# A change to a kernel

A Trainium2 kernel in raw Bass. Each change is traced through the code before it is run; then its result is given, and at the end why.

## The inputs

From the reference program:

~~~python
kernel_name = 'mk_conv_preact_d2_conv_nchw256_r2_3f93f1'
~~~

The reference program's inputs, by name, type and shape:

~~~text
x: float32 [2, 128, 32, 32]
L0_conv_Wq: float32 [8, 16, 16]
L0_conv_bq: float32 [8, 16]
L0_conv_Wk: float32 [8, 16, 16]
L0_conv_bk: float32 [8, 16]
L0_conv_Wv: float32 [8, 16, 16]
L0_conv_bv: float32 [8, 16]
L0_conv_Wp: float32 [8, 16, 16]
L0_conv_bp: float32 [8, 16]
L1_conv_conv_w: float32 [128, 1, 7, 7]
L1_conv_conv_b: float32 [128]
L1_conv_ln_g: float32 [128]
L1_conv_ln_b: float32 [128]
L1_conv_w1: float32 [128, 512]
L1_conv_b1: float32 [512]
L1_conv_w2: float32 [512, 128]
L1_conv_b2: float32 [128]
~~~

## The kernel

This version passes the check below. Parts that the changes do not touch are left out, as marked.

~~~python
from contextlib import ExitStack
import concourse.bass as bass
from concourse import mybir
F32 = mybir.dt.float32
BF16 = mybir.dt.bfloat16
F32R = mybir.dt.float32r
ACT = mybir.ActivationFunctionType
ALU = mybir.AluOpType
AX = mybir.AxisListType
P = 128
B = 2
HEADS, D = 8, 16
SIDE = 32
N = SIDE * SIDE
T = B * HEADS
NT = N // P
HALF = N // 2
PARTS = 2
TERMS = 3
STACK = TERMS * D
ROWS = STACK + PARTS
# ... lines 22 to 25 left out
SCALE = float(D) ** -0.5
VW = 32
PR = 4
KS = 7
PAD = KS // 2
WIDE = SIDE + 2 * PAD
PADDED = WIDE * WIDE
SHIFTS = 4
CG = P // SHIFTS
GROUPS = P // CG
SPAN = 2
# ... lines 37 to 44 stand in the diff
PIECES = ((0, 0, N), (1, 0, HALF), (1, HALF, N))
OUTPUTS = PIECES[:-1] + ((1, HALF, HALF + N // 4), (1, HALF + N // 4, N))
SPLIT = tuple(max(SIDE // 2, SIDE // 2 + n - 1 - PAD) for n in PE_ROWS)
TOP = tuple(n + PAD for n in SPLIT)
GN_EPS = 1e-5
LN_EPS = 1e-6
(C_GROUP, C_WQ, C_WK) = range(0, 3 * P, P)
(V_BQ, V_BK, V_BP, V_CB, V_G, V_B, V_B2, V_B1) = range(3 * P, 3 * P + 8)
C_SOON = V_B1 + FC
# ... lines 54 to 68 stand in the diff
        t, j = divmod(n, NT)
        uses += [("half", n, c) for c in range(2)]
        if j == TURN_AT:
            uses.append(("turn", t))
# ... lines 73 to 75 left out
def rows_of(t):
    return t // 2 % 2 * GROUP_ROWS
def cell_of(t):
    return (t // 4 * 2 + t % 2) % CELLS * N
# ... lines 80 to 86 stand in the diff
    with ExitStack() as ctx:
        def sb(name, shape, dt=F32):
            return ctx.enter_context(nc.sbuf_tensor(name, shape, dt))
        def sem(name):
            return ctx.enter_context(nc.semaphore(name))
        xs = sb("xs", [P, B, N])
# ... lines 93 to 95 left out
        bout = sb("bout", [P, 1])
# ... lines 97 to 101 left out
        diag = sb("diag", [P, N])
        va = sb("va", [P, T * NT * VW])
        pr = sb("pr", [P, PR, N])
        mx = sb("mx", [P, 2, NT])
        mparts = sb("mparts", [P, 2, PARTS * NT], F32R)
# ... lines 107 to 114 stand in the diff
        xr = sb("xr", [P, GROUPS, PADDED + SHIFTS])
        wt = sb("wt", [P, TAPS, CG])
        gn_tiles = [[sb(f"gn{k}_{n}", [P, m]) for n, m in (("stats", 12), ("chan", 2), ("dev", 1), ("spread", 1),
                                                           ("vareps", 1), ("rstd", 1), ("mean", 1))]
# ... lines 119 to 122 left out
        zeros = sb("zeros", [P, NT])
# ... lines 124 to 130 left out
        ps = ctx.enter_context(nc.psum_tensor("ps", [P, 8, HALF], F32))
# ... lines 132 to 135 left out
        def bank(*use):
            return ps[:, bank_of[use], :]
        def mt_of(s):
# ... lines 139 to 151 stand in the diff
        yn = yc2
        hid = [halves[0].rearrange("p (f n) -> p f n", f=FC), pr]
        fin = [oc[:, b, :] for b in range(B)]
        lower = ps[:, 4:6, :].rearrange("p a n -> p (a n)")
        upper = ps[:, 6:8, :].rearrange("p a n -> p (a n)")
        projected = [sm, [upper, lower]]
        conv_out = sm[0]
        centred = sm[1]
        mlp_out = lower
# ... lines 161 to 171 left out
        ident = w[:, C_ID:C_ID + P]
        centre = w[:, C_CENTRE:C_CENTRE + P]
        group = w[:, C_GROUP:C_GROUP + P]
        ones = w[:, C_ONES:C_ONES + P]
        def vec(c, n=1):
            return w[:, c:c + n]
        def image(tile):
            return tile.rearrange("p (a c) -> p a c", c=SIDE)
        def window(k, tap):
            _, lo, hi = PIECES[k]
            dy, dx = tap // KS, tap % KS
            return xpad[:, 0:PADDED].rearrange("p (a c) -> p a c", c=WIDE)[
                :, lo // SIDE + dy:hi // SIDE + dy, dx:dx + SIDE]
        def weight(tap):
            return w[:, C_CONV + tap:C_CONV + tap + 1]
        made = {}
        def S(name, b=None):
            full = name if b is None else f"{name}_{b}"
            if full not in made:
                made[full] = sem(full)
            return made[full]
# ... lines 193 to 203 left out
        ot_ready = sem("ot_ready")
        rd_ready = sem("rd_ready")
        ot_done = sem("ot_done")
        block = ctx.enter_context(nc.Block())
        def gn_out(n, k):
            where = bank(("mean", "var")[k]) if n == B else mi
            return where[:, GN_AT + 2 * n + k:GN_AT + 2 * n + k + 1]
        def gn_half(v, n, c, source, *arrived):
# ... lines 212 to 217 stand in the diff
        def gn_spread(v, n):
            _, chan, dev, spread, _, _, mean = gn_tiles[n]
            v.wait_ge(S("gn_mean"), n + 1)
            v.wait_ge(S("gn_chan"), n + 1)
            nc.vector.tensor_copy(mean[:, :], gn_out(n, 0)).then_inc(S("gn_mean2"), 1)
            v.wait_ge(S("gn_mean2"), n + 1)
            nc.vector.tensor_tensor(dev[:, :], chan[:, 0:1], mean[:, :], ALU.subtract).then_inc(S("gn_dev"), 1)
            v.wait_ge(S("gn_dev"), n + 1)
            nc.vector.scalar_tensor_tensor(out=spread[:, :], in0=dev[:, :], scalar=dev[:, 0:1], in1=chan[:, 1:2],
                                           op0=ALU.mult, op1=ALU.add).then_inc(S("gn_spread"), 1)
        def gn_vareps(v, n):
            v.wait_ge(S("gn_var"), n + 1)
            nc.vector.tensor_scalar(gn_tiles[n][4][:, :], gn_out(n, 1), GN_EPS, None, ALU.add)\
                .then_inc(S("gn_ve"), 1)
        def gn_apply(v, n, source, dest, done):
            rs, mean = gn_tiles[n][5:7]
            v.wait_ge(S("gn_rstd"), n + 1)
            nc.vector.tensor_scalar(dest, source, mean[:, 0:1], rs[:, 0:1],
                                    ALU.subtract, ALU.mult).then_inc(done, 1)
# ... lines 237 to 240 left out
        def gn_pe_var(t, n):
            t.wait_ge(S("gn_spread"), n + 1)
            nc.tensor.matmul(gn_out(n, 1), group, gn_tiles[n][3][:, :], start=True, stop=True)\
                .then_inc(S("gn_var"), 1)
        def gn_pool(g, n):
            ve, rs = gn_tiles[n][4:6]
            g.wait_ge(S("gn_ve"), n + 1)
            nc.gpsimd.tensor_tensor(rs[:, :], ve[:, :], power[:, 0:1], ALU.pow).then_inc(S("gn_rstd"), 1)
        def stack(queue, i, t, n):
            order, dst = ((Q_ORDER, qs), (K_ORDER, ks))[i]
            queue.wait_ge(S(f"part{i}{n}", t // HEADS), 2 - t // HEADS)
            h = t % HEADS
            for g in range(TERMS):
                if order[g] == n:
# ... lines 255 to 260 stand in the diff
                cols = slice(c * HALF, (c + 1) * HALF)
                sp.dma_start(xs[:, 0, cols], x[0][:, cols]).then_inc(S(f"x_half{c}"), 16)
            sp.dma_start(w[:, 0:C_SOON], wpack[:, 0:C_SOON]).then_inc(S("w_soon"), 16)
            sp.dma_start(xs[:, 1, :], x[1]).then_inc(S("x_1"), 16)
            sp.dma_start(w[:, C_SOON:C_END], wpack[:, C_SOON:C_END]).then_inc(S("w"), 16)
            sp.dma_start(bv[:, :], bvrow.rearrange("a p -> p a")).then_inc(S("bv"), 16)
            for n in range(PARTS):
                stack(sp, 0, 0, n)
            sp.wait_ge(S("part11", 0), 2)
            for n in range(PARTS):
                stack(sp, 0, 1, n)
            sp.wait_ge(S("minus"), 1)
# ... lines 273 to 281 left out
            sp.dma_start(w1s[:, :], w1).then_inc(S("w12"), 16)
            sp.dma_start(w2s[:, :, :], w2.rearrange("(f p) c -> p f c", p=P)).then_inc(S("w12"), 16)
            def row_max(s):
                sp.wait_ge(mt_done, s + 1)
# ... lines 286 to 288 left out
            def next_stack(t):
                if t not in (2, 3, 4, 6):
                    sp.wait_ge(st_ready, 2 * NT * (last_in_cell(t) + 1))
                for n in range(PARTS):
                    stack(sp, 0, t, n)
                    stack(sp, 1, t, n)
            def ends(b, h):
                return ((0, TOP[b] * WIDE), (TOP[b] * WIDE, (SIDE + PE_ROWS[b] - 1) * WIDE))[h]
# ... lines 297 to 330 stand in the diff
            sp.wait_ge(S("out"), 16 * len(OUTPUTS))
        @block.gpsimd
        def _(g):
            nc.gpsimd.memset(power[:, :], -0.5).then_inc(S("power"), 1)
            nc.gpsimd.memset(zeros[:, :], 0.0).then_inc(S("power"), 1)
# ... lines 336 to 338 left out
            nc.gpsimd.memset(va[:, :].rearrange("p (t v) -> p t v", v=VW)[:, :, D:D + 1], 1.0).then_inc(S("va0"), 1)
# ... lines 340 to 344 left out
            def split_max(s):
                r = s % 2
                if s >= 2:
                    g.wait_ge(mt_ready, s - 1)
                g.wait_ge(max_done, NT * s + NT)
                high, low = (mparts[:, r, n * NT:(n + 1) * NT] for n in range(PARTS))
                nc.gpsimd.tensor_copy(high, mx[:, r, :]).then_inc(m_step, 1)
                g.wait_ge(m_step, 2 * s + 1)
                nc.gpsimd.tensor_tensor(low, mx[:, r, :], high, ALU.subtract).then_inc(m_step, 1)
# ... lines 354 to 362 left out
            nc.gpsimd.memset(xpad[:, :], 0.0).then_inc(S("xpad0"), 1)
            nc.gpsimd.tensor_tensor(
                wt[:, :, :], w[:, C_TAPS:C_CONV].rearrange("p (m a) -> p m a", a=1).broadcast_to([P, TAPS, CG]),
                w[:, C_MASK:C_MASK + CG].rearrange("p (a c) -> p a c", a=1).broadcast_to([P, TAPS, CG]),
# ... lines 367 to 372 stand in the diff
                    if k == 0:
                        g.wait_ge(S("xpad", 0), 2)
                        nc.gpsimd.tensor_scalar(image(acc_pool), window(0, tap), weight(tap), 0.0, ALU.mult, ALU.add)\
                            .then_inc(S("pool_tap"), 1)
                    else:
                        g.wait_ge(S("pool_tap"), k)
                        nc.gpsimd.tensor_scalar(image(product), window(0, tap), weight(tap), 0.0, ALU.mult, ALU.add)\
                            .then_inc(S("pool_product"), 1)
                        g.wait_ge(S("pool_product"), k)
                        nc.gpsimd.tensor_tensor(acc_pool, acc_pool, product, ALU.add).then_inc(S("pool_tap"), 1)
            def ln_pow(k):
# ... lines 384 to 400 stand in the diff
            ln_pow(2)
        @block.scalar
        def _(a):
            a.wait_ge(S("power"), 2)
            nc.scalar.activation(loaded[:, :], zeros[:, 0:1], ACT.Exp).then_inc(S("loaded"), 1)
            a.wait_ge(S("w_soon"), 16)
            a.wait_ge(S("va0"), 2)
            def values(b):
                a.wait_ge(S("projv", b), 1)
                for c in range(2):
                    for j in range(4):
                        last = nc.scalar.activation(
# ... lines 413 to 415 left out
                last.then_inc(S("va", b), 1)
# ... lines 417 to 421 left out
            for i in range(2):
                for c in range(2):
                    a.wait_ge(S(f"proj{i}", 0), c + 1)
                    cols = slice(c * HALF, (c + 1) * HALF)
# ... lines 426 to 431 left out
            for i in range(2):
                a.wait_ge(S(f"proj{i}", 1), 2)
# ... lines 434 to 436 left out
                    .then_inc(S(f"copied{i}"), 1)
            copy_max(0)
            values(1)
# ... lines 440 to 446 stand in the diff
                    n = NT * t + j
                    for c in range(2):
                        a.wait_ge(st_ready, 2 * n + c + 1)
                        if c == 0 and n >= PR:
                            a.wait_ge(pv_done, n - PR + 1)
                        nc.scalar.activation(pr[:, n % PR, c * HALF:(c + 1) * HALF], bank("half", n, c), ACT.Exp,
                                             scale=SCALE).then_inc(exp_done, 1)
                    if j == 0 and t:
                        copy_u(t - 1)
                    if j == TURN_AT and t + 1 < T:
                        copy_max(t + 1)
                        if t:
                            copy_turned(t - 1)
                    if j in also:
                        also[j]()
            def copy_turned(t):
# ... lines 463 to 471 stand in the diff
                nc.scalar.activation(sq[b][:, lo:hi], centred[:, lo:hi], ACT.Square).then_inc(S("sq"), 1)
# ... lines 473 to 480 stand in the diff
                b, lo, hi = PIECES[k]
                for f in range(first, end):
                    a.wait_ge(S("hid"), FC * k + f + 1)
                    a.wait_ge(S("b1"), 1)
# ... lines 485 to 494 stand in the diff
            ln_square(2)
            ln_centred(2)
            gelus(1, 2)
            gelus(2)
        @block.vector
        def _(v):
            def low_part(i, c):
                v.wait_ge(S(f"part{i}0", 0), c + 1)
                cols = slice(c * HALF, (c + 1) * HALF)
# ... lines 504 to 524 left out
            nc.vector.tensor_tensor(bout[:, :], mi[:, GN_AT + 4 * B:GN_AT + 4 * B + 1], vec(V_BP), ALU.add)\
                .then_inc(S("bout"), 1)
# ... lines 527 to 531 left out
            def normalise(t):
                r = t % 2
                if t < T - 2:
# ... lines 535 to 546 stand in the diff
                    if j == TURN_AT and t:
                        normalise(t - 1)
                    if j in also:
                        also[j]()
            def residual(c):
                v.wait_ge(S("projp", 0), c + 1)
# ... lines 553 to 559 stand in the diff
                sums = image(acc[b][:, first:end])
                for n in range(lo, DVE_TAPS[b] if hi is None else min(hi, DVE_TAPS[b])):
                    tap = PE_TAPS[b] + n
                    if n == 0:
# ... lines 564 to 586 stand in the diff
            def ln_eps(k):
                v.wait_ge(S("ln_turned"), k + 1)
                nc.vector.tensor_scalar(vareps[:, k, 0:tiles(k)], var_turned(k), LN_EPS, None, ALU.add)\
                    .then_inc(S("ln_ve"), 1)
            def ln_diag(k):
                v.wait_ge(S("ln_rstd"), k + 1)
                if k:
                    v.wait_ge(S("scale"), k)
                nc.vector.tensor_tensor(
# ... lines 596 to 598 left out
                    .then_inc(S("diag"), 1)
            def ln_apply(k):
                b, lo, hi = PIECES[k]
                v.wait_ge(S("scale"), k + 1)
                v.wait_ge(S("yc"), k + 1)
                nc.vector.tensor_tensor(yn[:, b, lo:hi], yc[b][:, lo:hi], scale_out(k)[:, 0:hi - lo], ALU.mult)\
                    .then_inc(S("yn"), 1)
# ... lines 606 to 664 stand in the diff
            ln_copy(2)
            ln_eps(2)
            ln_diag(2)
# ... lines 668 to 671 left out
        def _(t_):
            def project(b, i, lo=0, hi=2):
                t_.wait_ge(S("xn", b), 1)
                if b:
                    t_.wait_ge(*((S("va", 0), 1) if i else (S("bout"), 1)))
                for c in range(lo, hi):
                    last = nc.tensor.matmul(projected[b][i][:, c * HALF:(c + 1) * HALF], vec(C_WQ + i * P, P),
                                            xn[:, b, c * HALF:(c + 1) * HALF], start=True, stop=True)
                    last.then_inc(S(f"proj{i}", b), 1)
# ... lines 681 to 695 left out
            def keep_busy(n):
                for _ in range(n):
                    nc.tensor.matmul(pv, warm[:, 0:P], warm[:, :], start=True, stop=True)
# ... lines 699 to 710 left out
            def scores(k, c):
# ... lines 712 to 718 left out
                last = nc.tensor.matmul(sm[k % 2][:, c * HALF:(c + 1) * HALF],
# ... lines 720 to 722 left out
                if c == 1:
                    last.then_inc(s_ready, 1)
            def free(*use):
# ... lines 726 to 731 left out
                elif kind == "turn":
                    t_.wait_ge(mt_done, min(of[0] + 2, T))
                    if T - 1 > of[0] > 0:
# ... lines 735 to 742 stand in the diff
                    t_.wait_ge(S("gn_mean2"), B + 1)
                elif kind == "var":
                    t_.wait_ge(S("gn_ve"), B + 1)
# ... lines 746 to 756 stand in the diff
                if j == 0 and c == 0:
                    t_.wait_ge(s_mrow[t % 2], 16 * (t // 2 + 1))
                rows = slice(rows_of(t), rows_of(t) + ROWS)
                nc.tensor.matmul(bank("half", n, c), ks[rows, cell_of(t) + j * P:cell_of(t) + (j + 1) * P],
                                 qs[rows, cell_of(t) + c * HALF:cell_of(t) + (c + 1) * HALF],
                                 start=True, stop=True).then_inc(st_ready, 1)
            def times_v(n):
# ... lines 764 to 767 left out
                for q in range(4):
                    last = nc.tensor.matmul(out_v[q * VW:(q + 1) * VW, :], va[:, n * VW:(n + 1) * VW],
                                            pr[:, n % PR, 2 * P * q:2 * P * (q + 1)],
                                            start=(j == 0), stop=(j == NT - 1))
                last.then_inc(pv_done, 1)
# ... lines 773 to 777 left out
            def head(t, also=()):
                for j in range(NT):
                    n = NT * t + j
                    both_scores(n)
# ... lines 782 to 788 stand in the diff
                        finish(*FINISH[t, j])
                    if j % 2 == 0 and n:
                        times_v(n - 2)
                        times_v(n - 1)
                    for at, function, *arguments in also:
                        if at == j:
# ... lines 795 to 807 stand in the diff
                    gn_pe_mean(t_, B)
                elif kind == "var":
                    gn_pe_var(t_, B)
# ... lines 811 to 833 left out
            t_.wait_ge(S("kones"), 32)
            t_.wait_ge(S("va", 1), 1)
            for t in range(T - 2):
# ... lines 837 to 843 stand in the diff
                for m in range(lo, hi):
                    dy, e = m // SPAN, m % SPAN
                    at = (dy + half * SIDE // 2) * WIDE + e * SHIFTS
                    for g in range(GROUPS):
                        rows = xr[:, g, at:at + SIDE // 2 * WIDE].rearrange("p (a c) -> p a c", c=WIDE)
                        last = nc.tensor.matmul(conv_out[g * CG:(g + 1) * CG, half * HALF:(half + 1) * HALF],
                                                wt[:, g * KS * SPAN + m, :], rows[:, :, 0:SIDE],
                                                start=(m == 0), stop=(m == PE_RUNS[b] - 1))
                if hi == PE_RUNS[b]:
                    last.then_inc(S(f"conv{half}", b), 1)
            def first_bias():
                t_.wait_ge(S("w12"), 32)
                t_.wait_ge(max_done, NT * T)
                for f in range(FC):
                    last = nc.tensor.matmul(sm[1][:, f:f + 1], w1s[:, f * P:(f + 1) * P], vec(V_B), start=True, stop=True)
                last.then_inc(S("lnb"), 1)
# ... lines 860 to 886 left out
            def ln_scale(k):
                t_.wait_ge(S("diag"), k + 1)
                t_.wait_ge(*((S("yn"), 2) if k == 2 else (S("yc"), k + 1)))
                for c in range(len(banks(k))):
                    last = nc.tensor.matmul(scale_out(k)[:, c * HALF:(c + 1) * HALF], ones,
                                            diag[:, c * HALF:(c + 1) * HALF], start=True, stop=True)
                last.then_inc(S("scale"), 1)
            def mlp(k, f, c=None):
                b = PIECES[k][0]
                if f == 0:
                    t_.wait_ge(S("yn"), k + 1)
                    t_.wait_ge(S("w1g"), 1)
                elif f >= 2:
                    t_.wait_ge(S("gelu"), FC * k + f - 1)
                for n, cols in enumerate(banks(k)):
                    if c is None or c == n:
                        last = nc.tensor.matmul(sm[f % 2][:, cols], w1g[:, f * P:(f + 1) * P],
                                                yn[:, b, cols], start=True, stop=True)
                if c != 0:
                    last.then_inc(S("hid"), 1)
            def mlp_down(k, f):
                b = PIECES[k][0]
                t_.wait_ge(S("gelu"), FC * k + f + 1)
                if f == 0:
# ... lines 911 to 917 stand in the diff
                if f == FC - 1:
                    last.then_inc(S("mlp"), 1)
# ... lines 920 to 950 stand in the diff
            centre_out(1)
            conv(1, 1, 2, 4)
            ln_var(1)
# ... lines 954 to 977 left out
def kernel(**inputs):
# ... lines 979 to 981 left out
    def get(name):
        return np.ascontiguousarray(inputs[name])
# ... lines 984 to 989 left out
    eye = np.eye(P, dtype=f32)
# ... lines 991 to 993 left out
    conv_w = get("L1_conv_conv_w").reshape(P, KS, KS)
    taps = np.zeros((SHIFTS, CG, GROUPS, KS, SPAN), conv_w.dtype)
    for s in range(SHIFTS):
# ... lines 997 to 1009 stand in the diff
        "bvrow": get("L0_conv_bv").reshape(1, P),
        "ones3": np.ones((PARTS, T * N), mybir.dt.np(BF16)),
        "w1": get("L1_conv_w1"),
# ... lines 1013 to 1021 left out
~~~

## The check

Each version is built for the chip and then run in the instruction-level simulator with its race detector on. The run must end, and the outputs must be finite and agree with the reference within bounds. A version can fail by a data race, a semaphore race, a deadlock, NaN or inf, wrong values, a read of memory that it has not written, or a refusal by the build. The simulator fills memory that was never written with NaN and refuses most reads of bytes that still belong to an earlier tile.

## Change 1, to the kernel above

~~~diff
--- before.py
+++ after.py
@@ -37,8 +37,8 @@
 TAPS = GROUPS * KS * SPAN
 HID = 4 * P
 FC = HID // P
-PE_RUNS = (7, 10)
-DVE_TAPS = (14, 14)
+PE_RUNS = (7, 9)
+DVE_TAPS = (12, 17)
 PE_TAPS = tuple(n // SPAN * KS + n % SPAN * SHIFTS for n in PE_RUNS)
 PE_ROWS = tuple(-(-n // SPAN) for n in PE_RUNS)
 POOL_TAPS = KS * KS - PE_TAPS[0] - DVE_TAPS[0]
@@ -54,15 +54,17 @@
 (C_WV, C_WP, C_ID, C_CENTRE, C_MEAN, C_ONES, C_MASK) = range(C_SOON, C_SOON + 7 * P, P)
 C_TAPS = C_MASK + CG
 C_CONV = C_TAPS + TAPS
-C_END = C_CONV + KS * KS
+C_DEN = C_CONV + KS * KS
+C_LAST = C_DEN + P
+C_END = C_LAST + P
 AHEAD = 2 * NT - 3
 LATER = 2
 UT_AT = 128
 GN_AT = 384
 TURN_AT = 4
 BANKS = (4, 5, 7)
-FINISH = {(HEADS, 6): ("oc", 0), (HEADS + 1, 0): ("oc", 1), (HEADS + 1, 6): ("proj", 0), (HEADS + 2, 0): ("proj", 1),
-          (HEADS + 2, 6): ("mean",), (HEADS + 3, 0): ("var",)}
+LAST = (HEADS - 1) * D
+FINISH = {(HEADS + 1, 0): ("proj", 0), (HEADS + 1, 2): ("proj", 1), (T - 2, 5): ("mean",), (T - 1, 0): ("var",)}
 def uses_of_banks():
     uses = []
     for n in range(T * NT):
@@ -80,7 +82,7 @@
 def last_in_cell(t):
     return max(s for s in range(t) if rows_of(s) == rows_of(t) and cell_of(s) == cell_of(t))
 def build(nc, x, wpack, bvrow, ones3, w1, w2, out):
-    pad_dram = nc.dram_tensor("pad_dram", (B, P, PADDED + SHIFTS), F32, kind="Internal").ap()
+    pad_dram = nc.dram_tensor("pad_dram", (P, PADDED + SHIFTS), F32, kind="Internal").ap()
     uses = uses_of_banks()
     bank_of = {use: BANKS[n % len(BANKS)] for n, use in enumerate(uses)}
     previous = {use: uses[n - len(BANKS)] for n, use in enumerate(uses) if n >= len(BANKS)}
@@ -107,8 +109,11 @@
         mrows = sb("mrows", [PARTS * NT, 2, P], F32R)
         u = sb("u", [P, 2, 2 * P])
         us = sb("us", [P, 2, 2 * P])
-        rden = sb("rden", [P, 2, 4, 2])
-        ot = sb("ot", [P, NT, T * D])
+        rden = sb("rden", [P, 2, 2 * P])
+        on = sb("on", [P, 2, 2 * P])
+        rowsums = sb("rowsums", [P, SIDE, KS])
+        inside = sb("inside", [P, N])
+        nshift = sb("nshift", [P, B])
         oc = sb("oc", [P, B, N])
         x1 = xs
         xpad = sb("xpad", [P, PADDED + SHIFTS])
@@ -139,13 +144,13 @@
             return (bank("turn", s - 1) if s else mi)[0:PARTS * NT, 0:P]
         def ut_of(t):
             return (bank("turn", t + 1) if t + 1 < T else mi)[:, UT_AT:UT_AT + 2 * P]
-        def otp_of(t):
-            return (us[:, t % 2, :] if t < T - 2 else ut_of(t)).rearrange("p (k q v) -> p q k v", q=4, v=VW)
+        def den_of(t):
+            return us[:, t % 2, :] if t < T - 2 else ut_of(t)
         halves = [hl[:, b, :, :, :].rearrange("p i r n -> p (i r n)").bitcast(F32) for b in range(B)]
         spare = halves[1]
         acc = [spare[:, b * N:(b + 1) * N] for b in range(B)]
-        acc_pool = spare[:, 2 * N:3 * N]
-        product = spare[:, 3 * N:4 * N]
+        acc_pool = halves[0][:, 0:N]
+        product = halves[0][:, N:2 * N]
         y = [xn[:, b, :] for b in range(B)]
         yc = [yc2[:, b, :] for b in range(B)]
         sq = y
@@ -212,6 +217,11 @@
             v.wait_ge(*arrived)
             nc.vector.bn_stats(gn_tiles[n][0][:, 6 * c:6 * c + 6],
                                source[:, c * HALF:(c + 1) * HALF]).then_inc(S("gn_stats"), 1)
+        def gn_shift(v, n):
+            rs, mean = gn_tiles[n][5:7]
+            v.wait_ge(S("gn_rstd"), n + 1)
+            nc.vector.tensor_scalar(nshift[:, n - B:n - B + 1], mean[:, 0:1], rs[:, 0:1], -1.0, ALU.mult, ALU.mult)\
+                .then_inc(S("gn_shift"), 1)
         def gn_aggregate(v, n):
             v.wait_ge(S("gn_stats"), 2 * n + 2)
             nc.vector.bn_aggr(gn_tiles[n][1][:, :], gn_tiles[n][0][:, :]).then_inc(S("gn_chan"), 1)
@@ -255,6 +265,9 @@
                     queue.dma_start(
                         dst[rows_of(t) + g * D:rows_of(t) + (g + 1) * D, cell_of(t):cell_of(t) + N].bitcast(F32),
                         hl[h * D:(h + 1) * D, t // HEADS, i, n, :].bitcast(F32)).then_inc(S("stack", t), 16)
+        inner = xpad[:, 0:PADDED].rearrange("p (a c) -> p a c", c=WIDE)[:, PAD:PAD + SIDE, PAD:PAD + SIDE]
+        def x1_rows(b, lo, hi):
+            return (image(x1[:, 0, :]) if b == 0 else inner)[:, lo // SIDE:hi // SIDE, :]
         @block.sync
         def _(sp):
             for c in range(2):
@@ -297,34 +310,48 @@
             def send_pad(b, h):
                 lo, hi = ends(b, h)
                 sp.wait_ge(S("xpad", b), h + 1)
-                sp.dma_start(pad_dram[b, :, lo + h * (SHIFTS - 1):hi + SHIFTS - 1],
+                sp.dma_start(pad_dram[:, lo + h * (SHIFTS - 1):hi + SHIFTS - 1],
                              xpad[:, lo + h * (SHIFTS - 1):hi + SHIFTS - 1]).then_inc(S(f"pad_sent{h}", b), 16)
             def fill(b, h):
                 lo, hi = ends(b, h)
                 sp.wait_ge(S(f"pad_sent{h}", b), 16)
-                if b and not h:
+                for s in range(SHIFTS):
+                    sp.dma_start(xr[s * CG:(s + 1) * CG, :, lo:hi],
+                                 pad_dram[:, lo + s:hi + s].rearrange("(g c) n -> c g n", c=CG))\
+                        .then_inc(S(f"rep{h}", b), 16)
+            def fill_directly(b, h):
+                lo, hi = ends(b, h)
+                sp.wait_ge(S("xpad", b), h + 1)
+                if h == 0:
                     sp.wait_ge(S("conv0", b - 1), 1)
                     sp.wait_ge(S("conv1", b - 1), 1)
                 for s in range(SHIFTS):
-                    sp.dma_start(xr[s * CG:(s + 1) * CG, :, lo:hi],
-                                 pad_dram[b, :, lo + s:hi + s].rearrange("(g c) n -> c g n", c=CG))\
-                        .then_inc(S(f"rep{h}", b), 16)
+                    for g in range(GROUPS):
+                        sp.dma_start(xr[s * CG:(s + 1) * CG, g, lo:hi], xpad[g * CG:(g + 1) * CG, lo + s:hi + s])\
+                            .then_inc(S(f"rep{h}", b), 16)
+            def collect(t):
+                b, h = divmod(t, HEADS)
+                sp.wait_ge(ot_done, t + 1)
+                for q in range(4):
+                    sp.dma_start(oc[h * D:(h + 1) * D, b, 2 * P * q:2 * P * (q + 1)], on[q * VW:q * VW + D, t % 2, :])\
+                        .then_inc(S("collected", t % 2), 16)
             row_max(0)
             for t in range(1, T):
                 row_max(t)
+                if t >= 2:
+                    collect(t - 2)
                 if t + 3 < T:
                     next_stack(t + 3)
-                if t == T - 4:
+                if t == T - 5:
                     send_pad(0, 0)
                     send_pad(0, 1)
+                elif t == T - 4:
+                    fill(0, 0)
                 elif t == T - 3:
-                    fill(0, 0)
-                elif t == T - 2:
                     fill(0, 1)
+            collect(T - 2)
             for h in range(2):
-                send_pad(1, h)
-            for h in range(2):
-                fill(1, h)
+                fill_directly(1, h)
             for k, (b, lo, hi) in enumerate(OUTPUTS):
                 sp.wait_ge(S("fin"), k + 1)
                 sp.dma_start(out[b][:, lo:hi], fin[b][:, lo:hi]).then_inc(S("out"), 16)
@@ -367,6 +394,29 @@
                 ALU.mult).then_inc(S("wt"), 1)
             g.wait_ge(S("w12"), 32)
             nc.gpsimd.tensor_scalar(w1g[:, :], w1s[:, :], vec(V_G), 0.0, ALU.mult, ALU.add).then_inc(S("w1g"), 1)
+            def add_in(n, to, what):
+                if n:
+                    g.wait_ge(S("inside"), n)
+                else:
+                    g.wait_ge(S("inside0"), 2)
+                nc.gpsimd.tensor_tensor(to, to, what, ALU.add).then_inc(S("inside"), 1)
+            def valid(d):
+                return max(0, PAD - d), min(SIDE, SIDE + PAD - d)
+            def taps_inside():
+                nc.gpsimd.memset(rowsums[:, :, :], 0.0).then_inc(S("inside0"), 1)
+                nc.gpsimd.memset(inside[:, :], 0.0).then_inc(S("inside0"), 1)
+                for d in range(KS):
+                    lo, hi = valid(d)
+                    add_in(d, rowsums[:, lo:hi, :],
+                           w[:, C_CONV + d * KS:C_CONV + (d + 1) * KS].rearrange("p (a d) -> p a d", a=1)
+                           .broadcast_to([P, hi - lo, KS]))
+                for d in range(KS):
+                    lo, hi = valid(d)
+                    add_in(KS + d, image(inside)[:, :, lo:hi], rowsums[:, :, d:d + 1].broadcast_to([P, SIDE, hi - lo]))
+            def pad_image():
+                g.wait_ge(S("xpad0"), 1)
+                g.wait_ge(S("x1", 0), 2)
+                nc.gpsimd.tensor_copy(inner, image(x1[:, 0, :])).then_inc(S("xpad", 0), 2)
             def conv_taps(lo, hi):
                 for k in range(lo, hi):
                     tap = PE_TAPS[0] + DVE_TAPS[0] + k
@@ -384,17 +434,22 @@
                 g.wait_ge(S("ln_ve"), k + 1)
                 nc.gpsimd.tensor_tensor(rstd[:, k, 0:tiles(k)], vareps[:, k, 0:tiles(k)], power[:, 0:tiles(k)],
                                         ALU.pow).then_inc(S("ln_rstd"), 1)
-            for s in range(2, T - 3):
+            split_max(2)
+            taps_inside()
+            for s in range(3, HEADS + 4):
                 split_max(s)
+            pad_image()
+            g.wait_ge(S("stack", HEADS - 1), 16 * 2 * TERMS)
+            conv_taps(0, 2)
+            split_max(T - 4)
+            conv_taps(2, 5)
+            split_max(T - 3)
+            conv_taps(5, 8)
+            split_max(T - 2)
+            conv_taps(8, 11)
+            split_max(T - 1)
+            conv_taps(11, POOL_TAPS)
             gn_pool(g, B)
-            g.wait_ge(S("stack", T - 1), 16 * 2 * TERMS)
-            conv_taps(0, 1)
-            split_max(T - 3)
-            conv_taps(1, 3)
-            split_max(T - 2)
-            conv_taps(3, 5)
-            split_max(T - 1)
-            conv_taps(5, POOL_TAPS)
             ln_pow(0)
             gn_pool(g, B + 1)
             ln_pow(1)
@@ -440,7 +495,7 @@
             def copy_u(t):
                 a.wait_ge(pv_done, NT * t + NT)
                 if t >= 2:
-                    a.wait_ge(ot_ready, t - 1)
+                    a.wait_ge(ot_done, t - 1)
                 nc.scalar.activation(u[:, t % 2, :], out_v, ACT.Copy).then_inc(u_ready, 1)
             def head(t, also={}):
                 for j in range(NT):
@@ -463,9 +518,6 @@
                 if t >= 2:
                     a.wait_ge(ot_done, t - 1)
                 nc.scalar.activation(us[:, t % 2, :], ut_of(t), ACT.Copy).then_inc(us_ready, 1)
-            def copy_oc(c):
-                a.wait_ge(S("ot_T", 0), c + 1)
-                nc.scalar.activation(oc[:, 0, c * HALF:(c + 1) * HALF], bank("oc", c), ACT.Copy).then_inc(S("oc", 0), 1)
             def ln_square(k):
                 b, lo, hi = PIECES[k]
                 a.wait_ge(S("centred"), k + 1)
@@ -473,8 +525,7 @@
             def ln_centred(k):
                 b, lo, hi = PIECES[k]
                 nc.scalar.activation(yc[b][:, lo:hi], centred[:, lo:hi], ACT.Copy).then_inc(S("yc"), 1)
-            also = {HEADS: {6: lambda: copy_oc(0)}, HEADS + 1: {0: lambda: copy_oc(1)},
-                    T - 1: {2: lambda: ln_square(0), 3: lambda: ln_centred(0)}}
+            also = {T - 1: {4: lambda: ln_square(0), 5: lambda: ln_centred(0)}}
             for t in range(T):
                 head(t, also.get(t, {}))
             def gelus(k, first=0, end=FC):
@@ -485,10 +536,7 @@
                     nc.scalar.activation(hid[b][:, f, lo:hi], sm[f % 2][:, lo:hi], ACT.Gelu,
                                          bias=b1s[:, f:f + 1]).then_inc(S("gelu"), 1)
             copy_u(T - 1)
-            gelus(0, 0, 1)
-            a.wait_ge(S("ot_T", 1), 1)
-            nc.scalar.activation(oc[:, 1, 0:HALF], lower[:, 0:HALF], ACT.Copy).then_inc(S("oc", 1), 1)
-            gelus(0, 1)
+            gelus(0)
             ln_square(1)
             ln_centred(1)
             gelus(1, 0, 2)
@@ -535,12 +583,11 @@
                     v.wait_ge(us_ready, t + 1)
                 else:
                     v.wait_ge(ot_ready, t + 1)
-                nc.vector.reciprocal(rden[:, r, :, :], otp_of(t)[:, :, :, D]).then_inc(rd_ready, 1)
+                if t >= 2:
+                    v.wait_ge(S("collected", r), 64 * (t // 2))
+                nc.vector.reciprocal(rden[:, r, :], den_of(t)).then_inc(rd_ready, 1)
                 v.wait_ge(rd_ready, t + 1)
-                nc.vector.tensor_tensor(
-                    ot[:, :, t * D:(t + 1) * D].rearrange("p (q k) d -> p q k d", k=2),
-                    otp_of(t)[:, :, :, 0:D],
-                    rden[:, r, :, :].rearrange("p q (k a) -> p q k a", a=1).broadcast_to([P, 4, 2, D]), ALU.mult).then_inc(ot_done, 1)
+                nc.vector.tensor_tensor(on[:, r, :], u[:, r, :], rden[:, r, :], ALU.mult).then_inc(ot_done, 1)
             def head(t, also={}):
                 for j in range(NT):
                     maxima(*divmod(NT * t + j + AHEAD, NT))
@@ -553,7 +600,6 @@
                 cols = slice(c * HALF, (c + 1) * HALF)
                 nc.vector.scalar_tensor_tensor(out=x1[:, 0, cols], in0=bank("proj", c), scalar=bout[:, 0:1], in1=xs[:, 0, cols],
                                                op0=ALU.add, op1=ALU.add).then_inc(S("x1", 0), 1)
-            inner = xpad[:, 0:PADDED].rearrange("p (a c) -> p a c", c=WIDE)[:, PAD:PAD + SIDE, PAD:PAD + SIDE]
             def conv_taps(k, lo, hi=None):
                 b, first, end = PIECES[k]
                 before = DVE_TAPS[b] * (k - b)
@@ -564,23 +610,35 @@
                         v.wait_ge(S("xpad", b), 2)
                         if b == 0:
                             v.wait_ge(S("stack", T - 1), 16 * 2 * TERMS)
-                        nc.vector.tensor_scalar(sums, window(k, tap), weight(tap), vec(V_CB), ALU.mult, ALU.add)\
+                        nc.vector.tensor_scalar(sums, window(k, tap), weight(tap), 0.0, ALU.mult, ALU.add)\
                             .then_inc(S("dve_tap", b), 1)
                     else:
                         v.wait_ge(S("dve_tap", b), before + n)
                         nc.vector.scalar_tensor_tensor(out=sums, in0=window(k, tap), scalar=weight(tap), in1=sums,
                                                        op0=ALU.mult, op1=ALU.add).then_inc(S("dve_tap", b), 1)
+            def border(b):
+                v.wait_ge(S("gn_shift"), b + 1)
+                v.wait_ge(S("inside"), 2 * KS)
+                if b:
+                    v.wait_ge(S("scale"), 1)
+                nc.vector.tensor_scalar(diag[:, :], inside[:, :], nshift[:, b:b + 1], vec(V_CB), ALU.mult, ALU.add)\
+                    .then_inc(S("border"), 1)
             def conv_sum(k):
                 b, lo, hi = PIECES[k]
+                rs = gn_tiles[B + b][5][:, 0:1]
                 v.wait_ge(S("dve_tap", b), DVE_TAPS[b] * (k - b + 1))
                 if b == 0:
                     v.wait_ge(S("pool_tap"), POOL_TAPS)
                     nc.vector.tensor_tensor(acc[0], acc[0], acc_pool, ALU.add).then_inc(S("acc"), 1)
                     v.wait_ge(S("acc"), 1)
+                v.wait_ge(S("border"), b + 1)
+                nc.vector.scalar_tensor_tensor(out=acc[b][:, lo:hi], in0=acc[b][:, lo:hi], scalar=rs, in1=diag[:, lo:hi],
+                                               op0=ALU.mult, op1=ALU.add).then_inc(S("scaled"), 1)
+                v.wait_ge(S("scaled"), k + 1)
                 v.wait_ge(S(f"conv{lo // HALF}", b), 1)
                 v.wait_ge(S(f"conv{hi // HALF - 1}", b), 1)
-                nc.vector.tensor_tensor(y[b][:, lo:hi], conv_out[:, lo:hi], acc[b][:, lo:hi], ALU.add)\
-                    .then_inc(S("y"), 1)
+                nc.vector.scalar_tensor_tensor(out=y[b][:, lo:hi], in0=conv_out[:, lo:hi], scalar=rs, in1=acc[b][:, lo:hi],
+                                               op0=ALU.mult, op1=ALU.add).then_inc(S("y"), 1)
             def ln_copy(k):
                 v.wait_ge(S("ln_var"), k + 1)
                 nc.vector.tensor_copy(variance[:, k, 0:quarter(k)], var_out(k)).then_inc(S("ln_row"), 1)
@@ -606,59 +664,72 @@
             def output(k):
                 for b, lo, hi in OUTPUTS[k:] if k == len(PIECES) - 1 else OUTPUTS[k:k + 1]:
                     v.wait_ge(S("mlp"), k + 1)
-                    nc.vector.scalar_tensor_tensor(out=fin[b][:, lo:hi], in0=mlp_out[:, lo:hi], scalar=vec(V_B2),
-                                                   in1=x1[:, b, lo:hi], op0=ALU.add, op1=ALU.add).then_inc(S("fin"), 1)
-            def apply_mid(b, c):
-                rows = slice(c * SPLIT[b], SPLIT[b] if c == 0 else SIDE)
-                v.wait_ge(S("xpad0"), 1)
-                gn_apply(v, B + b, image(x1[:, b, :])[:, rows, :], inner[:, rows, :], S("xpad", b))
+                    nc.vector.scalar_tensor_tensor(out=image(fin[b][:, lo:hi]), in0=image(mlp_out[:, lo:hi]),
+                                                   scalar=vec(V_B2), in1=x1_rows(b, lo, hi),
+                                                   op0=ALU.add, op1=ALU.add).then_inc(S("fin"), 1)
+            def residual_padded(c):
+                lo, hi = (0, SPLIT[1] * SIDE) if c == 0 else (SPLIT[1] * SIDE, N)
+                if c == 0:
+                    v.wait_ge(S("pool_tap"), POOL_TAPS)
+                    v.wait_ge(S("dve_tap", 0), DVE_TAPS[0])
+                    for h in range(2):
+                        v.wait_ge(S(f"pad_sent{h}", 0), 16)
+                    v.wait_ge(S("projp", 1), 1)
+                nc.vector.scalar_tensor_tensor(out=inner[:, lo // SIDE:hi // SIDE, :], in0=image(lower[:, lo:hi]),
+                                               scalar=bout[:, 0:1], in1=image(xs[:, 1, lo:hi]),
+                                               op0=ALU.add, op1=ALU.add).then_inc(S("xpad", 1), 1)
             for k in range(AHEAD):
                 maxima(*divmod(k, NT))
-            also = {HEADS + 1: {6: lambda: residual(0), 7: lambda: gn_half(v, B, 0, x1[:, 0, :], S("x1", 0), 1)},
-                    HEADS + 2: {0: lambda: residual(1),
-                                2: lambda: gn_half(v, B, 1, x1[:, 0, :], S("x1", 0), 2),
-                                3: lambda: gn_aggregate(v, B),
-                                6: lambda: gn_spread(v, B)},
-                    HEADS + 3: {0: lambda: gn_vareps(v, B), 2: lambda: apply_mid(0, 0), 3: lambda: apply_mid(0, 1)}}
+            also = {HEADS + 1: {1: lambda: residual(0), 3: lambda: residual(1)}}
             for t in range(T - 2):
                 head(t, also.get(t, {}))
             for k in range(NT * (T - 2) + AHEAD, NT * T):
                 maxima(*divmod(k, NT))
-            conv_taps(0, 0, 4)
+            for c in range(2):
+                gn_half(v, B, c, x1[:, 0, :], S("x1", 0), 2)
+            gn_aggregate(v, B)
+            conv_taps(0, 0, 2)
             normalise(T - 3)
-            conv_taps(0, 4)
+            conv_taps(0, 2, 5)
+            gn_spread(v, B)
+            conv_taps(0, 5, 7)
             v.wait_ge(S("lnb"), 1)
             nc.vector.tensor_tensor(b1s[:, :], sm[1][:, 0:FC], vec(V_B1, FC), ALU.add).then_inc(S("b1"), 1)
+            conv_taps(0, 7, 10)
+            gn_vareps(v, B)
+            conv_taps(0, 10)
+            gn_shift(v, B)
+            border(0)
             conv_sum(0)
             normalise(T - 2)
             ln_copy(0)
             ln_eps(0)
             ln_diag(0)
+            normalise(T - 1)
             ln_apply(0)
-            normalise(T - 1)
-            v.wait_ge(S("ot_T", 1), 2)
-            nc.vector.tensor_copy(oc[:, 1, HALF:N], lower[:, HALF:N]).then_inc(S("oc_low"), 1)
             for c in range(2):
-                v.wait_ge(S("projp", 1), c + 1)
-                cols = slice(c * HALF, (c + 1) * HALF)
-                nc.vector.scalar_tensor_tensor(out=x1[:, 1, cols], in0=lower[:, cols], scalar=bout[:, 0:1],
-                                               in1=xs[:, 1, cols], op0=ALU.add, op1=ALU.add).then_inc(S("x1", 1), 1)
+                residual_padded(c)
             for c in range(2):
-                gn_half(v, B + 1, c, x1[:, 1, :], S("x1", 1), c + 1)
+                v.wait_ge(S("xpad", 1), 2)
+                nc.vector.bn_stats(gn_tiles[B + 1][0][:, 6 * c:6 * c + 6],
+                                   inner[:, c * SIDE // 2:(c + 1) * SIDE // 2, :]).then_inc(S("gn_stats"), 1)
             gn_aggregate(v, B + 1)
+            conv_taps(1, 0, 4)
             gn_spread(v, B + 1)
+            conv_taps(1, 4, 8)
             gn_vareps(v, B + 1)
-            for h in range(2):
-                v.wait_ge(S(f"pad_sent{h}", 0), 16)
-            for c in range(2):
-                apply_mid(1, c)
-            conv_taps(1, 0)
+            conv_taps(1, 8)
+            gn_shift(v, B + 1)
+            border(1)
             conv_taps(2, 0, 4)
             output(0)
-            conv_taps(2, 4)
+            conv_taps(2, 4, 9)
             conv_sum(1)
+            conv_taps(2, 9, 11)
             ln_copy(1)
+            conv_taps(2, 11, 13)
             ln_eps(1)
+            conv_taps(2, 13)
             ln_diag(1)
             ln_apply(1)
             conv_sum(2)
@@ -735,8 +806,6 @@
                         t_.wait_ge(us_ready, of[0])
                     elif of[0]:
                         t_.wait_ge(ot_done, of[0])
-                elif kind == "oc":
-                    t_.wait_ge(S("oc", 0), of[0] + 1)
                 elif kind == "proj":
                     t_.wait_ge(S("x1", 0), of[0] + 1)
                 elif kind == "mean":
@@ -746,11 +815,9 @@
             def turn_max(s):
                 t_.wait_ge(m_step, 2 * s + 2)
                 nc.tensor.transpose(mt_of(s), mparts[:, s % 2, :].bitcast(F32), ident).then_inc(mt_ready, 1)
-            def turn_u(t):
+            def denominators(t):
                 t_.wait_ge(u_ready, t + 1)
-                for i in range(2):
-                    last = nc.tensor.transpose(ut_of(t)[:, i * P:(i + 1) * P], u[:, t % 2, i * P:(i + 1) * P], ident)
-                last.then_inc(ot_ready, 1)
+                nc.tensor.matmul(ut_of(t), vec(C_DEN, P), u[:, t % 2, :], start=True, stop=True).then_inc(ot_ready, 1)
             def scores_t(n, c):
                 t, j = divmod(n, NT)
                 free("half", n, c)
@@ -782,7 +849,7 @@
                     if j == TURN_AT:
                         free("turn", t)
                         if t:
-                            turn_u(t - 1)
+                            denominators(t - 1)
                         if t + 1 < T:
                             turn_max(t + 1)
                     if (t, j) in FINISH:
@@ -795,13 +862,9 @@
                             function(*arguments)
             def finish(kind, *of):
                 free(kind, *of)
-                if kind == "oc":
-                    t_.wait_ge(ot_done, HEADS)
-                    for i in range(NT // 2):
-                        last = nc.tensor.transpose(bank("oc", *of)[:, i * P:(i + 1) * P], ot[:, of[0] * NT // 2 + i, 0:P], ident)
-                    last.then_inc(S("ot_T", 0), 1)
-                elif kind == "proj":
-                    t_.wait_ge(S("oc", 0), of[0] + 1)
+                if kind == "proj":
+                    for r in range(2):
+                        t_.wait_ge(S("collected", r), 64 * HEADS // 2)
                     nc.tensor.matmul(bank("proj", *of), vec(C_WP, P), oc[:, 0, of[0] * HALF:(of[0] + 1) * HALF],
                                      start=True, stop=True).then_inc(S("projp", 0), 1)
                 elif kind == "mean":
@@ -837,7 +900,7 @@
                 head(t)
             def conv(b, half, lo, hi):
                 if lo == 0:
-                    t_.wait_ge(S(f"rep{half}", b), 16 * SHIFTS)
+                    t_.wait_ge(S(f"rep{half}", b), 16 * SHIFTS * (GROUPS if b else 1))
                     if b == 0:
                         t_.wait_ge(S("wt"), 1)
                         t_.wait_ge(max_done, NT * T - 1)
@@ -911,7 +974,7 @@
                     if k:
                         t_.wait_ge(S("fin"), 1)
                     else:
-                        t_.wait_ge(S("x1", 1), 2)
+                        t_.wait_ge(S("xpad", 1), 2)
                 for cols in banks(k):
                     last = nc.tensor.matmul(mlp_out[:, cols], w2s[:, f, :], hid[b][:, f, cols],
                                             start=(f == 0), stop=(f == FC - 1), skip_group_check=True)
@@ -920,31 +983,32 @@
             units = PE_RUNS[0]
             quads = [(conv, 0, n // units, n % units, n % units + 1) for n in range(2 * units)]
             head(T - 2, [(5, first_bias)] + [(3 + n // 3, *quads[n]) for n in range(2 * units)])
-            head(T - 1, [(1, centre_out, 0), (3, ln_var, 0), (5, ln_turn, 0), (7, ln_scale, 0)])
+            head(T - 1, [(3, centre_out, 0), (6, ln_var, 0), (7, ln_turn, 0)])
             times_v(NT * T - 2)
             times_v(NT * T - 1)
-            mlp(0, 0, 0)
-            turn_u(T - 1)
-            mlp(0, 0, 1)
+            for r in range(2):
+                t_.wait_ge(S("collected", r), 64 * (HEADS - r))
+            for c in range(2):
+                nc.tensor.matmul(lower[:, c * HALF:(c + 1) * HALF], w[0:LAST, C_WP:C_WP + P],
+                                 oc[0:LAST, 1, c * HALF:(c + 1) * HALF], start=True, stop=False, skip_group_check=True)
+            denominators(T - 1)
+            ln_scale(0)
             t_.wait_ge(ot_done, T)
-            for i in range(NT):
-                last = nc.tensor.transpose(lower[:, i * P:(i + 1) * P], ot[:, i, P:2 * P], ident)
-                if i % (NT // 2) == NT // 2 - 1:
-                    last.then_inc(S("ot_T", 1), 1)
-            mlp(0, 1, 0)
-            for c, done in enumerate((S("oc", 1), S("oc_low"))):
-                t_.wait_ge(done, 1)
-                nc.tensor.matmul(lower[:, c * HALF:(c + 1) * HALF], vec(C_WP, P), oc[:, 1, c * HALF:(c + 1) * HALF],
-                                 start=True, stop=True).then_inc(S("projp", 1), 1)
-            mlp(0, 1, 1)
+            for q in range(4):
+                last = nc.tensor.matmul(lower[:, 2 * P * q:2 * P * (q + 1)], w[q * VW:(q + 1) * VW, C_LAST:C_LAST + P],
+                                        on[q * VW:(q + 1) * VW, (T - 1) % 2, :], start=False, stop=True,
+                                        skip_group_check=True)
+            last.then_inc(S("projp", 1), 1)
+            mlp(0, 0)
+            mlp(0, 1)
             mlp(0, 2)
             gn_pe_mean(t_, B + 1)
             mlp(0, 3, 0)
+            mlp(0, 3, 1)
+            mlp_down(0, 0)
             gn_pe_var(t_, B + 1)
-            mlp(0, 3, 1)
-            for f in range(FC):
+            for f in range(1, FC):
                 mlp_down(0, f)
-            keep_busy(16)
             units = PE_RUNS[1]
             conv(1, 0, 0, units)
             conv(1, 1, 0, 2)
@@ -997,13 +1061,17 @@
         for e in range(SPAN):
             if e * SHIFTS + s < KS:
                 taps[s, :, :, :, e] = conv_w[:, :, e * SHIFTS + s].reshape(GROUPS, CG, KS).transpose(1, 0, 2)
+    den = np.kron(np.eye(4, dtype=f32), np.outer(np.arange(VW) == D, np.ones(VW)).astype(f32))
+    last = np.zeros((4, VW, P), get("L0_conv_Wp").dtype)
     columns = [get(n).reshape(P, 1) for n in ("L0_conv_bq", "L0_conv_bk", "L0_conv_bp", "L1_conv_conv_b",
                                               "L1_conv_ln_g", "L1_conv_ln_b", "L1_conv_b2")]
     wq, wk, wv, wp = (heads_on_diagonal(get(f"L0_conv_W{n}")) for n in "qkvp")
+    last[:, 0:D, :] = wp[(HEADS - 1) * D:HEADS * D, :]
+    last = last.reshape(P, P)
     wpack = np.concatenate(
         [in_group, wq, wk] + columns + [get("L1_conv_b1").reshape(FC, P).T]
         + [wv, wp, eye, centre, np.full((P, P), 1.0 / P, f32), np.ones((P, P), f32), mask,
-           taps.reshape(P, TAPS), conv_w.reshape(P, KS * KS)], axis=1)
+           taps.reshape(P, TAPS), conv_w.reshape(P, KS * KS), den, last], axis=1)
     arrays = {
         "x": get("x").reshape(B, P, N),
         "wpack": np.ascontiguousarray(wpack),
~~~

### Trace

1. Hunks in order.
 - Constants: `PE_RUNS` (7,9), `DVE_TAPS` (12,17).
 - `C_DEN`, `C_LAST` added to `w`; `FINISH` loses "oc" and moves proj, mean and var.
 - `pad_dram` loses its batch axis; `ot` goes; `rden` grows; `on`, `rowsums`, `inside`, `nshift` come.
 - `otp_of` becomes `den_of`; `acc_pool` and `product` move to `halves[0]`.
 - `gn_shift`, `x1_rows`, `fill_directly`, `collect` are added; Pool gets `taps_inside`, `pad_image` and a new interleaving.
 - Scalar loses the `oc` copies; LN work moves to j=4,5 of the last head.
 - Vector: new `normalise`, `border`, scaled `conv_sum`, `residual_padded`, `bn_stats` on `inner`.
 - Tensor: `denominators`, split last projection, new tail order. Host: `den`, `last`.

2. Tap counts. `PE_TAPS` = 7//2*7+4 = 25 and 9//2*7+4 = 32. `POOL_TAPS` = 49-25-12 = 12; image 1 has 32+17 = 49. Pool ranges 0-2, 2-5, 5-8, 8-11, 11-12 cover 12. Vector ranges for image 0 are 0,2,5,7,10,12; for piece 1 0,4,8,17; for piece 2 0,4,9,11,13,17. `conv_sum` waits for 12, 17, 34. All agree.

3. Geometry. `PE_ROWS` = (4,5), `SPLIT` = (16,17), `TOP` = (19,20). Half 0 of image 1 reads padded rows 0..19, which is 20 rows. `fill_directly` half 0 reads up to `20*38+3`, the left zeros of row 20, which `inner` (from column 3) never writes. Half 1 reaches row 36, and 31+4 = 35 is the last row used. Sixteen DMAs of 16 give 256, equal to `16 * SHIFTS * GROUPS`.

4. Can `collected` be met by the wrong DMAs? Each head adds 64 on its parity. `normalise(t)` waits `64 * (t // 2)` before `ot_done` becomes t+1, and `collect(t)` waits for that. So head 8 cannot add before heads 0,2,4,6 gave 256. Projection 0 waits 256 on both; the tail waits 512 (heads 0..14 even) and 448 (1..13). No mixing. `on[r]` is rewritten only after its readers finish.

5. Is `u` held long enough? `normalise` now reads `u[:, r, :]`. `copy_u` waits `ot_done, t - 1`, which is `normalise(t-2)` completed. The changed wait closes it.

6. Could `collect` stall the sync queue? At t, `row_max(t)` goes first, then `collect(t-2)` needs `normalise(t-2)`, which up to t = 14 runs in vector head t-1 at j=4 after PE's `denominators(t-2)`, issued just before `turn_max(t)`. `next_stack(t+3)` is first needed by maxima around head t+1, j=3. No cycle. `send_pad(0,0)` at t=11 needs `pad_image`, which needs `x1` at 2 from head 9 (j=1,3). Projection at (9,0) needs `collect(7)`, issued at t=9 after head 8 j=4. Ordered. The scores production lines are left out, but (9,0)/(9,1) leaves the next user of the bank two steps off.

7. Denominators. `den` has 1 at row q*32+16 for all 32 columns of block q, so each row of the output holds that block's sum. This multiplies every row of `u`, so a NaN in rows 17..31 would spread. `times_v` in the passing version reads all 32 columns of `va`, under a check that refuses unwritten reads, and `a.wait_ge(S("va0"), 2)` covers two fills; the first fill's line is left out. If those columns are zero, as that fill suggests, rows 17..31 become 0 and row 16 becomes 1; `last` has zeros there.

8. Moved `acc_pool`. `halves[0]` is the stack source of heads 0..7. Pool waits `S("stack", HEADS - 1)` at 96, and DMA completion is not FIFO. Heads 0..6 are covered by `split_max(11)`: `max_done` 96 requires scores from those stacks. Gelu later writes the same bytes, behind `hid`, `yn`, `conv_sum(0)`, which waited for 12 pool taps.

9. Border algebra. `rowsums` and `inside` sum the weights of the valid taps: d=0 gives rows 3..31, d=3 gives 0..31, d=6 gives 0..28. Fourteen additions make `inside` 14 = `2 * KS`. The result is rs*conv - mean*rs*inside + bias, the convolution of the normalised, zero-padded image. Taps start from 0.0, so the bias is counted once.

10. `diag` reuse. `border(1)` waits `scale` 1. `ln_diag(1)` may overwrite before `conv_sum(2)` reads; its columns are in left-out lines, but `ln_scale` reads only `0:HALF` for a one-bank piece, and `conv_sum(2)` reads `HALF:N`. Disjoint on that reading. `ln_diag(0)` follows `scaled` 1.

11. End of head 15. PE: `centre_out` at j=3 waits for `conv_sum(0)`, whose chain is mean at (14,5), var at (15,0), Pool power after its taps, `gn_shift`, `border`. `split_max(T-1)` precedes `gn_pool`, so `turn_max(15)` at (14,4) is not blocked. `normalise(14)` then waits for `denominators(14)` at (15,4), and `free` of that bank waits `ot_done` 15. `ln_turn` at j=7 follows `ln_copy(0)`. `normalise(15)` sits before `ln_apply(0)`, while PE does `denominators(15)`, `ln_scale(0)`, then waits `ot_done` 16. No cycle.

12. Does moving `ln_scale(0)` out expose `var_turned`? PE now writes `lower` and `ut_of(15)` with no wait on `ln_ve`. In the earlier code scores and `times_v` at j=6 also ran between turn and scale, touching banks 4, 5, 7 and the `pv` bank; that points to `sm` as its place. The definition is left out.

13. Last projection. Writing `lower` follows `times_v(127)`, hence all exps, and `collected` 512, hence `normalise(14)`. K=112 with start=True sets the bits in both banks; four K=32 matmuls add 256 columns each. These use row tiles 0, 32, 64, 96, two per bank. The Trainium skill's PSUM page warns that different row tiles writing one bank at once can collide; its TensorE page says matmuls complete in issue order. Whether the simulator flags two TensorE writes is not shown. This is the first real hardware risk, left open.

14. `xpad` for image 1: `residual_padded` waits for pool taps, vector taps, both `pad_sent` and `projp`. All readers are covered. `mlp_down(0,0)` waits `xpad` 2 before overwriting `lower`. `bn_stats` now takes a [P,16,32] operand of 512 elements; the Trainium skill does not say if this form is refused.

15. Space. Added: 1024 + 1984 + 2048 + 896 + 4096 + 8 = 10056 bytes; removed 8192. Growth is under 2 KiB; the total cannot be formed.

16. Weighing. No printed line yields a race, hang or wrong value. The riskiest new access is the write into `xpad` while image 0 still uses it, closed by `v.wait_ge(S("pool_tap"), POOL_TAPS)` and its neighbours. The row-tile accumulation and the 3-D `bn_stats` remain the doubts. The forecast is a pass.

Verdict before the run: it passes the check (chance of passing: 76 in 100).

### Result

The version failed with a data race.

~~~text
PsumBankConflict: PSUM bank conflict (core 0): PE WRITE(ps) and the earlier PE WRITE(ps) both use PSUM bank 4, partitions 0-31, and nothing orders them: the earlier instruction is PE instruction #1215 and engine PE is only synchronized with PE instructions through #1212. PSUM collision: two Tensor Engine matmuls from different row tiles (stationary operands at SBUF partitions 0 and 32, tiling mode 32x128) write the same PSUM bank quadrant (partitions 0-127 and 0-127) without ordering. The PE array runs different row tiles of one tiling mode concurrently; on trn2 this is NRT error 1004 (PSUM_COLLISION) at 4 or more fp32 columns per matmul and silently wrong sums at 1-2 columns.
Prior Instruction I-3923 :  PE Matmult wait:S[ot_done]>=16 out=[dt.float32@ps_set+2048:[[4096, 128], [1, 256]]] in=[dt.float32@on_set+256:[[512, 32], [1, 256]], dt.float32@w_set+1428:[[1556, 32], [1, 128]]] start_tensor_calc=False stop_tensor_calc=True tile_size=(32, 128) tile_position=(0, 0) 
Current Instruction I-3924 :  PE Matmult out=[dt.float32@ps_set+2304:[[4096, 128], [1, 256]]] in=[dt.float32@on_set+16640:[[512, 32], [1, 256]], dt.float32@w_set+51220:[[1556, 32], [1, 128]]] start_tensor_calc=False stop_tensor_calc=True tile_size=(32, 128) tile_position=(32, 0) 
~~~

## Trying a fix

Step 13 found it: I-3923 is its `q` = 0 matmul, row tile 0, and I-3924 is `q` = 1, row tile 32, both in bank 4. `q` = 2 and 3 repeat this in bank 5. Each needs its predecessor's completion.

~~~diff
--- before.py
+++ after.py
@@ -675,5 +675,5 @@
                     for h in range(2):
                         v.wait_ge(S(f"pad_sent{h}", 0), 16)
-                    v.wait_ge(S("projp", 1), 1)
+                    v.wait_ge(S("projp", 1), 4)
                 nc.vector.scalar_tensor_tensor(out=inner[:, lo // SIDE:hi // SIDE, :], in0=image(lower[:, lo:hi]),
                                                scalar=bout[:, 0:1], in1=image(xs[:, 1, lo:hi]),
@@ -996,8 +996,9 @@
             t_.wait_ge(ot_done, T)
             for q in range(4):
-                last = nc.tensor.matmul(lower[:, 2 * P * q:2 * P * (q + 1)], w[q * VW:(q + 1) * VW, C_LAST:C_LAST + P],
-                                        on[q * VW:(q + 1) * VW, (T - 1) % 2, :], start=False, stop=True,
-                                        skip_group_check=True)
-            last.then_inc(S("projp", 1), 1)
+                if q:
+                    t_.wait_ge(S("projp", 1), q)
+                nc.tensor.matmul(lower[:, 2 * P * q:2 * P * (q + 1)], w[q * VW:(q + 1) * VW, C_LAST:C_LAST + P],
+                                 on[q * VW:(q + 1) * VW, (T - 1) % 2, :], start=False, stop=True,
+                                 skip_group_check=True).then_inc(S("projp", 1), 1)
             mlp(0, 0)
             mlp(0, 1)
~~~

Each matmul after the first starts only once its predecessor has raised `projp`, so no two row tiles overlap in bank 4 or 5. The count ends at 4, which `residual_padded` now awaits; no semaphore is added, and each wait counts only earlier increments, so no cycle forms. What may remain is a fault hidden behind this one: `bn_stats` on `inner`, `fill_directly`, or the reuse of `diag`. Those traces hold on the printed lines, so a pass is likelier. Chance of passing: 80 in 100.

The patched version passed the check.

The run confirms that ordering the row tiles clears the collision; the patched version was not run on a chip. The patch cures the fault but adds more order than needed. "Each needs its predecessor's completion" is false for `q` = 2, which enters bank 5 while `q` = 1 is in bank 4; that overlap is given up. "Those traces hold on the printed lines" overstates: step 10 leans on left-out lines, and step 14 left `bn_stats` open.

## Why change 1 failed

The rule that decides the case is in the Trainium skill's PSUM page: two TensorE writes from different row tiles of one tiling mode into one bank and quadrant can collide when nothing orders them, even on disjoint columns, and software must order them. Before the change, the last projection took `vec(C_WP, P)` and all partitions of `oc[:, 1, ...]`, so its matmuls never left one row tile. That page reports error 1004 at 4 or more fp32 columns per matmul, and these matmuls write 256.

The trace in hindsight. Step 13 reached the right place and the PSUM page's warning. It then set against that the statement that matmuls complete in issue order, and left the point open because the simulator's behaviour was "not shown". Completion order does not prevent overlap: the TensorE page describes row tiles running concurrently, and the PSUM page measures the collision for this pairing. The printed loop has no wait or increment between `q` = 0 and `q` = 1, which settles it. Step 16's "No printed line yields a race, hang or wrong value" is therefore false. It forecast a pass although no line closed that doubt, and ranked a closed `xpad` access as the riskiest.

Step 12 inferred where `var_turned` lies from the order of the earlier code. The patched version keeps the new place of `ln_scale(0)`, so that was not a fault under this check. It also keeps the `bn_stats` form questioned in step 14, so that doubt was not a fault under this check.

To carry over. When a matmul is split along K into pieces that run in different row tiles, compute each output's bank and quadrants. Two row tiles of one tiling mode that write the same quadrant of the same bank need a completion wait or an explicit drain between them, even on disjoint columns and on the same engine.
